# A change to a kernel

A Trainium2 kernel in Tile for eight cores. Each change is traced through the code before it is run; then its result is given, and at the end why.

## The inputs

From the reference program:

~~~python
kernel_name = 'mk_flamingo_gated_d1_seqx_r8_827809'
~~~

The reference program's inputs, by name, type and shape, before any split over the cores:

~~~text
x: bfloat16 [16, 256, 128]
ctx_1024: bfloat16 [16, 1601, 128]
g_xattn: bfloat16 [1]
g_ffn: bfloat16 [1]
L0_xattn_ln_g: bfloat16 [128]
L0_xattn_ln_b: bfloat16 [128]
L0_xattn_cln_g: bfloat16 [128]
L0_xattn_cln_b: bfloat16 [128]
L0_xattn_Wq: bfloat16 [128, 1024]
L0_xattn_Wkv: bfloat16 [128, 128]
L0_xattn_Wo: bfloat16 [1024, 128]
L0_xattn_Wff1: bfloat16 [128, 1024]
L0_xattn_Wff2: bfloat16 [512, 128]
L0_ffn_router_w: bfloat16 [8, 128]
L0_ffn_w1: bfloat16 [8, 128, 512]
L0_ffn_w2: bfloat16 [8, 512, 128]
~~~

## The kernel

This version passes the check below.

~~~python
from collections import deque
import concourse.bass as bass
import concourse.tile as tile
from concourse import mybir
from concourse.masks import make_identity
BF = mybir.dt.bfloat16
F32 = mybir.dt.float32
I32 = mybir.dt.int32
U32 = mybir.dt.uint32
AF = mybir.ActivationFunctionType
OP = mybir.AluOpType
AX = mybir.AxisListType
ET = mybir.EngineType
EPS = 1e-5
def input_shard_spec():
    c = ("core_a", "core_b", "hbm")
    return {"x": (c, None, None), "ctx_1024": (c, None, None)}
def kernel(tc, ins, outs):
    nc = tc.nc
    out = outs[0]
    V, A, G, PE = nc.vector, nc.scalar, nc.gpsimd, nc.tensor
    x, ctx = ins["x"], ins["ctx_1024"]
    with (
        tc.sbuf_pool(name="const", bufs=1) as cp,
        tc.sbuf_pool(name="work", bufs=2) as wp,
        tc.sbuf_pool(name="ptile", bufs=4) as ptp,
        tc.psum_pool(name="ps_s", bufs=2) as ps_s,
        tc.psum_pool(name="ps_o", bufs=2) as ps_o,
        tc.psum_pool(name="ps_m", bufs=2) as ps_m,
        tc.manual_schedule(engines={ET.PE, ET.Activation, ET.DVE, ET.Pool}),
    ):
        xs = cp.tile([128, 2, 2, 128], BF, name="xs")
        cx = cp.tile([128, 2, 12, 128], BF, name="cx")
        cxt = cp.tile([128, 128], BF, name="cxt")
        cxl = cp.tile([2, 128], BF, name="cxl")
        wq = cp.tile([128, 1024], BF, name="wq")
        wkk = cp.tile([128, 128], BF, name="wkk")
        wk2 = cp.tile([128, 128], BF, name="wk2")
        wo = cp.tile([128, 8, 128], BF, name="wo")
        wf1 = cp.tile([128, 1024], BF, name="wf1")
        wf2 = cp.tile([128, 4, 128], BF, name="wf2")
        rw = cp.tile([8, 128], BF, name="rw")
        w1 = cp.tile([128, 8, 512], BF, name="w1")
        w2 = cp.tile([128, 8, 4, 128], BF, name="w2")
        cvec = cp.tile([128, 4], BF, name="cvec")
        ident = cp.tile([128, 128], BF, name="ident")
        gg = cp.tile([128, 2], BF, name="gg")
        def cmain(b):
            return ctx[b, 0:1536, :].rearrange("(p t) d -> p t d", t=12)
        make_identity(nc, ident[:])
        nc.sync.dma_start(out=xs[:, 0], in_=x[0].rearrange("(j p) d -> p j d", j=2))
        nc.sync.dma_start(out=cx[:, 0, 0:4], in_=cmain(0)[:, 0:4])
        for i, n in enumerate(("ln_g", "ln_b", "cln_g", "cln_b")):
            nc.scalar.dma_start(out=cvec[:, i : i + 1], in_=ins["L0_xattn_" + n][:].rearrange("(p o) -> p o", o=1))
        nc.sync.dma_start(out=wkk[:, 0:128], in_=ins["L0_xattn_Wkv"][:, :])
        nc.sync.dma_start(out=wq[:], in_=ins["L0_xattn_Wq"][:, :])
        nc.sync.dma_start(out=cx[:, 0, 4:12], in_=cmain(0)[:, 4:12])
        for b in range(2):
            nc.sync.dma_start(out=cxt[b * 64 : (b + 1) * 64, :], in_=ctx[b, 1536:1600, :])
        nc.sync.dma_start(out=cxl[:], in_=ctx[:, 1600, :])
        nc.sync.dma_start(out=xs[:, 1], in_=x[1].rearrange("(j p) d -> p j d", j=2))
        nc.sync.dma_start(out=cx[:, 1], in_=cmain(1))
        G.dma_start(out=gg[:, 0:1], in_=ins["g_xattn"][:].partition_broadcast(128))
        G.dma_start(out=gg[:, 1:2], in_=ins["g_ffn"][:].partition_broadcast(128))
        nc.sync.dma_start(out=rw[:], in_=ins["L0_ffn_router_w"][:, :])
        nc.sync.dma_start(out=wf1[:], in_=ins["L0_xattn_Wff1"][:, :])
        nc.sync.dma_start(out=wo[:], in_=ins["L0_xattn_Wo"][:, :].rearrange("(c p) d -> p c d", p=128))
        nc.sync.dma_start(out=wf2[:], in_=ins["L0_xattn_Wff2"][:, :].rearrange("(c p) d -> p c d", p=128))
        nc.sync.dma_start(out=w1[:], in_=ins["L0_ffn_w1"][:, :, :].rearrange("e d h -> d e h"))
        for e in range(8):
            nc.sync.dma_start(out=w2[:, e], in_=ins["L0_ffn_w2"][e].rearrange("(c p) d -> p c d", p=128))
        cv32 = cp.tile([128, 4], F32, name="cv32")
        tg = cp.tile([128, 2], F32, name="tg")
        qT = cp.tile([128, 2, 2, 8, 128], BF, name="qT")
        kT = [cp.tile([128, 1536], BF, name=f"kT{b}") for b in range(2)]
        ktt = [cp.tile([128, 64], BF, name=f"ktt{b}") for b in range(2)]
        ktl = [cp.tile([128, 2], BF, name=f"ktl{b}") for b in range(2)]
        va = [cp.tile([128, 12, 65], BF, name=f"va{b}") for b in range(2)]
        vt = [cp.tile([128, 65], BF, name=f"vt{b}") for b in range(2)]
        vl = [cp.tile([128, 65], F32, name=f"vl{b}") for b in range(2)]
        iota = cp.tile([128, 8], F32, name="iota")
        for b in range(2):
            G.memset(va[b][:, :, 64:65], 1.0)
            G.memset(vt[b][:, 64:65], 1.0)
            G.memset(vl[b][:, 64:65], 1.0)
            G.memset(ktl[b][:], 0.0)
        for e in range(8):
            G.memset(iota[:, e : e + 1], float(e))
        def rsqrt(v, n, np_=128):
            y = wp.tile([128, n], F32, name="rs_y", tag=f"rs_y{n}", bufs=3)
            t = wp.tile([128, n], F32, name="rs_t", tag=f"rs_t{n}")
            V.tensor_scalar(out=y[:np_].bitcast(I32), in0=v.bitcast(I32), scalar1=-0.5, scalar2=1597463007.0, op0=OP.mult, op1=OP.add)
            for _ in range(2):
                V.scalar_tensor_tensor(out=t[:np_], in0=y[:np_], scalar=-0.5, in1=v, op0=OP.mult, op1=OP.mult)
                V.tensor_mul(t[:np_], t[:np_], y[:np_])
                V.scalar_tensor_tensor(out=y[:np_], in0=t[:np_], scalar=1.5, in1=y[:np_], op0=OP.add, op1=OP.mult)
            return y
        def ln_stats(srcs, np_=128, double=()):
            T = len(srcs)
            st = wp.tile([128, T, 6], F32, name="ln_st", tag=f"ln_st{T}")
            mv = wp.tile([128, T, 2], F32, name="ln_mv", tag=f"ln_mv{T}", bufs=3)
            vv = wp.tile([128, T], F32, name="ln_vv", tag=f"ln_vv{T}")
            for t, src in enumerate(srcs):
                V.bn_stats(st[:np_, t], src)
            for t in range(T):
                V.bn_aggr(mv[:np_, t], st[:np_, t])
            n2 = len(double)
            if n2:
                V.tensor_scalar(out=vv[:np_, 0:n2], in0=mv[:np_, 0:n2, 1], scalar1=1.0 + EPS, scalar2=EPS * EPS, op0=OP.mult, op1=OP.add)
            if n2 < T:
                V.tensor_scalar_add(vv[:np_, n2:T], mv[:np_, n2:T, 1], EPS)
            return mv, rsqrt(vv[:np_], T, np_)
        def ln_neg(mv, rs, T, np_=128):
            nm = wp.tile([128, T], F32, name="ln_nm", tag=f"ln_nm{T}")
            V.scalar_tensor_tensor(out=nm[:np_], in0=mv[:np_, :, 0], scalar=-1.0, in1=rs[:np_], op0=OP.mult, op1=OP.mult)
            return nm
        def ln_out(z, src, mv, rs, t, np_=128):
            V.tensor_scalar(out=z, in0=src, scalar1=mv[:np_, t, 0:1], scalar2=rs[:np_, t : t + 1], op0=OP.subtract, op1=OP.mult)
        def ln_out_pool(z, src, nm, rs, t, np_=128):
            G.tensor_scalar(out=z, in0=src, scalar1=rs[:np_, t : t + 1], scalar2=nm[:np_, t : t + 1], op0=OP.mult, op1=OP.add)
        def affine(eng, dst, src, k):
            if eng is A:
                A.activation(out=dst, in_=src, func=AF.Identity, scale=cv32[:, k : k + 1], bias=cv32[:, k + 1 : k + 2])
            else:
                V.tensor_scalar(out=dst, in0=src, scalar1=cv32[:, k : k + 1], scalar2=cv32[:, k + 1 : k + 2], op0=OP.mult, op1=OP.add)
        def copy(eng, dst, src):
            if eng is A:
                A.activation(out=dst, in_=src, func=AF.Copy)
            else:
                V.tensor_copy(dst, src)
        xnT = cp.tile([128, 2, 2, 128], BF, name="xnT")
        zx = [cp.tile([128, 2, 128], BF, name=f"zx{b}") for b in range(2)]
        zc = [cp.tile([128, 12, 128], BF, name=f"zc{b}") for b in range(2)]
        cnT = [cp.tile([128, 1536], BF, name=f"cnT{b}") for b in range(2)]
        def x_tr(b, j, eng=V):
            pt = ps_m.tile([128, 128], BF, name="pt", tag="m")
            PE.transpose(pt[:], zx[b][:, j], ident[:])
            affine(eng, xnT[:, b, j], pt[:], 0)
        def scaled(eng, dst, src):
            if eng is A:
                A.activation(out=dst, in_=src, func=AF.Copy, scale=0.125)
            else:
                V.tensor_scalar(out=dst, in0=src, scalar1=0.125, scalar2=None, op0=OP.mult)
        def q_proj(b, j, c, engs=(V,)):
            pq = ps_m.tile([128, 4, 128], F32, name="pq", tag="m")
            for i in range(4):
                cc = 4 * c + i
                PE.matmul(pq[:, i], lhsT=wq[:, cc * 128 : (cc + 1) * 128], rhs=xnT[:, b, j], start=True, stop=True)
            n = 4 // len(engs)
            for i, eng in enumerate(engs):
                scaled(eng, qT[:, b, j, 4 * c + i * n : 4 * c + (i + 1) * n], pq[:, i * n : (i + 1) * n])
        def kv_tr(b, t0, T, eng=V):
            pt = ps_m.tile([128, 4, 128], BF, name="pt4", tag="m")
            for t in range(T):
                PE.transpose(pt[:, t], zc[b][:, t0 + t], ident[:])
            affine(eng, cnT[b][:, t0 * 128 : (t0 + T) * 128], pt[:, 0:T].rearrange("p j t -> p (j t)"), 2)
        def k_mm(b, t0, T, eng=V):
            pk = ps_m.tile([128, 512], F32, name="pk", tag="m")
            PE.matmul(pk[:, 0 : T * 128], lhsT=wk2[:], rhs=cnT[b][:, t0 * 128 : (t0 + T) * 128], start=True, stop=True)
            copy(eng, kT[b][:, t0 * 128 : (t0 + T) * 128], pk[:, 0 : T * 128])
        def v_mm(b, t0, T, eng=V):
            pv = ps_m.tile([128, 4, 64], F32, name="pv", tag="m")
            for t in range(T):
                PE.matmul(pv[:, t], lhsT=cnT[b][:, (t0 + t) * 128 : (t0 + t + 1) * 128], rhs=wkk[:, 64:128], start=True, stop=True)
            copy(eng, va[b][:, t0 : t0 + T, 0:64], pv[:, 0:T])
        zt = cp.tile([128, 128], BF, name="zt")
        zl = cp.tile([2, 128], BF, name="zl")
        cnt = cp.tile([128, 2, 128], BF, name="cnt")
        cnl = cp.tile([128, 2, 128], BF, name="cnl")
        def tail_ln():
            mv, rs = ln_stats([cxt[:]])
            ln_out(zt[:], cxt[:], mv, rs, 0)
            mv, rs = ln_stats([cxl[:]], 2)
            ln_out(zl[:], cxl[:], mv, rs, 0, 2)
        def tail_tr():
            pt = ps_m.tile([128, 130], BF, name="ptt", tag="m")
            PE.transpose(pt[:, 0:128], zt[:], ident[:])
            PE.transpose(pt[:, 128:130], zl[:], ident[0:2, 0:2])
            for b in range(2):
                affine(V, cnt[:, b, 0:64], pt[:, b * 64 : (b + 1) * 64], 2)
                affine(V, cnl[:, b, 0:1], pt[:, 128 + b : 129 + b], 2)
                G.tensor_copy(cnt[:, b, 64:128], cnt[:, b, 0:64])
                G.tensor_copy(cnl[:, b, 1:128], cnl[:, b, 0:1].to_broadcast([128, 127]))
        def tail_mm(b):
            pk = ps_m.tile([128, 256], F32, name="pkt", tag="m")
            PE.matmul(pk[:, 0:64], lhsT=wk2[:], rhs=cnt[:, b, 0:64], start=True, stop=True)
            PE.matmul(pk[:, 64:65], lhsT=wk2[:], rhs=cnl[:, b, 0:1], start=True, stop=True)
            PE.matmul(pk[:, 128:192], lhsT=cnt[:, b, :], rhs=wkk[:, 64:128], start=True, stop=True)
            PE.matmul(pk[:, 192:256], lhsT=cnl[:, b, :], rhs=wkk[:, 64:128], start=True, stop=True)
            V.tensor_copy(ktt[b][:], pk[:, 0:64])
            V.tensor_copy(ktl[b][0:64, 0:1], pk[0:64, 64:65])
            V.tensor_copy(ktl[b][64:128, 1:2], pk[64:128, 64:65])
            V.tensor_copy(vt[b][:, 0:64], pk[:, 128:192])
            V.tensor_copy(vl[b][:, 0:64], pk[:, 192:256])
        oi = [cp.tile([128, 16, 65], F32, name=f"oi{i}") for i in range(2)]
        base = [cp.tile([128, 16, 65], F32, name=f"base{i}") for i in range(2)]
        on = [cp.tile([128, 16, 64], BF, name=f"on{q}") for q in range(4)]
        plast = [cp.tile([128, 16], F32, name=f"pl{q}") for q in range(4)]
        rec = cp.tile([128, 4, 16, 1], F32, name="rec")
        def qcols(q, c, half):
            return qT[64 * half : 64 * half + 64, q // 2, q % 2, 4 * c : 4 * c + 4, :].rearrange("p h t -> p (h t)")
        def heads(t, c, half):
            return t[:, 8 * c + half : 8 * c + half + 7 : 2]
        def p_last(q):
            ps = ps_m.tile([128, 16], F32, name="psl", tag="m")
            for h in range(8):
                PE.matmul(ps[:, 2 * h : 2 * h + 2], lhsT=qT[:, q // 2, q % 2, h, :], rhs=ktl[q // 2][:], start=True, stop=True)
            A.activation(out=plast[q][:], in_=ps[:], func=AF.Exp)
            bc = plast[q][:].rearrange("p (h o) -> p h o", o=1).to_broadcast([128, 16, 65])
            G.tensor_mul(base[q % 2][:], bc, vl[q // 2][:].rearrange("p (o d) -> p o d", o=1).to_broadcast([128, 16, 65]))
        def normalise(q, c, half, src):
            r = heads(rec[:, q], c, half)
            V.reciprocal(r, src[:, :, 64:65])
            V.tensor_mul(heads(on[q], c, half), src[:, :, 0:64], r.to_broadcast([128, 4, 64]))
        def finish_heads(q, c, os_):
            tmp = []
            for half in range(2):
                tmp.append(wp.tile([128, 4, 65], F32, name="otmp", bufs=4))
                V.tensor_add(tmp[half][:], heads(oi[q % 2], c, half), os_[half][:])
            for half in range(2):
                normalise(q, c, half, tmp[half])
        class Tail:
            def __init__(self, q, last):
                self.q, self.last = q, last
            def qk(self, s):
                kt = ktt[self.q // 2]
                for c in range(2):
                    for half in range(2):
                        PE.matmul(s[64 * c : 64 * c + 64, half * 512 : (half + 1) * 512], lhsT=kt[64 * half : 64 * half + 64, :], rhs=qcols(self.q, c, half), start=True, stop=True)
            def pv(self, p):
                q = self.q
                os_ = [[ps_o.tile([128, 4, 65], F32, name="o", tag="o") for _ in range(2)], [ps_m.tile([128, 4, 65], F32, name="om", tag="m") for _ in range(2)]]
                for half in range(2):
                    for i in range(4):
                        k = half * 4 + i
                        for c in range(2):
                            r = slice(64 * c, 64 * c + 64)
                            PE.matmul(os_[c][half][:, i], lhsT=p[r, k * 128 : (k + 1) * 128], rhs=vt[q // 2][r, :], start=i == 0, stop=True, skip_group_check=True)
                for c in range(2):
                    if self.last:
                        finish_heads(q, c, os_[c])
                    else:
                        for half in range(2):
                            V.tensor_add(heads(oi[q % 2], c, half), heads(base[q % 2], c, half), os_[c][half][:])
        class Main:
            def __init__(self, q, c, t, os_, tail_last):
                self.q, self.c, self.t, self.os, self.tail_last = q, c, t, os_, tail_last
            def qk(self, s):
                b = self.q // 2
                for half in range(2):
                    PE.matmul(s[:, half * 512 : (half + 1) * 512], lhsT=kT[b][64 * half : 64 * half + 64, self.t * 128 : (self.t + 1) * 128], rhs=qcols(self.q, self.c, half), start=True, stop=True)
            def pv(self, p):
                q, c, t = self.q, self.c, self.t
                if t == 0:
                    self.os.extend(ps_o.tile([128, 4, 65], F32, name="o", tag="o") for _ in range(2))
                for half in range(2):
                    o = self.os[half]
                    for i in range(4):
                        k = half * 4 + i
                        PE.matmul(o[:, i], lhsT=p[:, k * 128 : (k + 1) * 128], rhs=va[q // 2][:, t], start=t == 0 and i == 0, stop=t == 11, skip_group_check=True)
                if t == 11:
                    if self.tail_last:
                        for half in range(2):
                            V.tensor_add(heads(oi[q % 2], c, half), heads(base[q % 2], c, half), self.os[half][:])
                    else:
                        finish_heads(q, c, self.os)
        def quarter(q, tail_last=False):
            steps = []
            for c in range(2):
                os_ = []
                steps += [Main(q, c, t, os_, tail_last) for t in range(12)]
            return steps + [Tail(q, True)] if tail_last else [Tail(q, False)] + steps
        early, late = deque(), deque()
        def run_attention(steps):
            credit = 0.0
            ps = []
            n = len(steps)
            lim = 10**6
            for f in reversed(early):
                lim = min(lim, f[1])
                f[1] = lim
            ready = 0
            for i in range(n + 2):
                if i < n:
                    s = ps_s.tile([128, 1024], F32, name="s", tag="s")
                    steps[i].qk(s)
                    p = ptp.tile([128, 1024], BF, name="p", tag="p")
                    A.activation(out=p[:], in_=s[:], func=AF.Exp)
                    ps.append(p)
                if i >= 2:
                    steps[i - 2].pv(ps[i - 2])
                credit = min(credit + 230.0, 460.0)
                while early and (credit > 0 or early[0][1] <= i):
                    cost, due, _, fn = early.popleft()
                    fn()
                    credit -= cost
                while late and credit > 0 and i >= max(ready, late[0][1]):
                    cost, _, gap, fn = late.popleft()
                    fn()
                    credit -= cost
                    ready = i + gap
            while early:
                early.popleft()[3]()
            while late:
                late.popleft()[3]()
        def soon(cost, fn, due=10**6):
            early.append([cost, due, 0, fn])
        def later(cost, fn, gap=0, after=0):
            late.append([cost, after, gap, fn])
        aT = cp.tile([128, 4, 512], BF, name="aT")
        fft = [cp.tile([128, 512], F32, name=f"fft{c}") for c in range(2)]
        def ff_gate(c):
            pg = ps_m.tile([128, 512], F32, name="pg", tag="m")
            PE.matmul(pg[:], lhsT=wf1[:, 512 + c * 128 : 512 + (c + 1) * 128], rhs=xnT[:].rearrange("p b j t -> p (b j t)"), start=True, stop=True)
            t = fft[c % 2]
            A.activation(out=t[:], in_=pg[:], func=AF.Tanh, scale=0.5)
            V.scalar_tensor_tensor(out=t[:], in0=t[:], scalar=1.0, in1=pg[:], op0=OP.add, op1=OP.mult)
        def ff_h(c):
            ph = ps_m.tile([128, 512], F32, name="ph", tag="m")
            PE.matmul(ph[:], lhsT=wf1[:, c * 128 : (c + 1) * 128], rhs=xnT[:].rearrange("p b j t -> p (b j t)"), start=True, stop=True)
            V.scalar_tensor_tensor(out=aT[:, c], in0=fft[c % 2][:], scalar=0.5, in1=ph[:], op0=OP.mult, op1=OP.mult)
        x2 = cp.tile([128, 4, 128], F32, name="x2")
        zT = cp.tile([128, 4, 128], BF, name="zT")
        cw = cp.tile([128, 4, 8], F32, name="cw")
        wr = cp.tile([128, 8], BF, name="wr")
        oT = [cp.tile([128, 8, 128], BF, name=f"oT{q}") for q in range(2)]
        z2 = [cp.tile([128, 128], BF, name=f"z2{q}") for q in range(2)]
        def consts2():
            prw = ps_m.tile([128, 8], BF, name="prw", tag="m")
            PE.transpose(prw[:], rw[:], ident[0:8, 0:8])
            V.tensor_copy(wr[:], prw[:])
            A.activation(out=tg[:], in_=gg[:], func=AF.Tanh)
        def o_tr(q, g):
            pt = ps_m.tile([128, 4, 128], BF, name="pto", tag="m")
            for i in range(4):
                c = g * 4 + i
                PE.transpose(pt[:, i], on[q][:, 2 * c : 2 * c + 2, :].rearrange("p h d -> p (h d)"), ident[:])
            V.tensor_copy(oT[q % 2][:, g * 4 : (g + 1) * 4], pt[:])
        def o_proj(q):
            po = ps_m.tile([128, 128], F32, name="po", tag="m")
            for c in range(4):
                PE.matmul(po[:], lhsT=aT[:, c, q * 128 : (q + 1) * 128], rhs=wf2[:, c], start=c == 0, stop=False)
            for c in range(8):
                PE.matmul(po[:], lhsT=oT[q % 2][:, c], rhs=wo[:, c], start=False, stop=c == 7)
            V.scalar_tensor_tensor(out=x2[:, q], in0=po[:], scalar=tg[:, 0:1], in1=xs[:, q // 2, q % 2], op0=OP.mult, op1=OP.add)
        def x2_ln(q):
            mv, rs = ln_stats([x2[:, q]])
            ln_out(z2[q % 2][:], x2[:, q], mv, rs, 0)
        def z_tr(q):
            pt = ps_m.tile([128, 128], BF, name="ptz", tag="m")
            PE.transpose(pt[:], z2[q % 2][:], ident[:])
            V.tensor_copy(zT[:, q], pt[:])
        rt = {}
        def router_a(q):
            pr = ps_m.tile([128, 8], F32, name="pr", tag="m")
            lg = wp.tile([128, 8], F32, name="lg")
            mx = wp.tile([128, 8], F32, name="mx")
            ix = wp.tile([128, 8], U32, name="ix")
            fx = wp.tile([128, 8], F32, name="fx")
            e = wp.tile([128, 8], F32, name="re")
            t = wp.tile([128, 8], F32, name="rt")
            k = wp.tile([128, 8], F32, name="rk")
            sm = wp.tile([128, 4], F32, name="rsm")
            rt[q] = (lg, fx, e, t, k, sm)
            PE.matmul(pr[:], lhsT=zT[:, q], rhs=wr[:], start=True, stop=True)
            V.tensor_copy(lg[:], pr[:])
            V.max(mx[:], lg[:])
            V.max_index(ix[:], mx[:], lg[:])
            V.tensor_copy(fx[:], ix[:])
            V.tensor_scalar(out=lg[:], in0=lg[:], scalar1=mx[:, 0:1], scalar2=None, op0=OP.subtract)
        def router_b(q):
            lg, fx, e, t, k, sm = rt[q]
            A.activation(out=t[:], in_=lg[:], func=AF.Tanh, scale=0.5)
            V.tensor_scalar(out=e[:], in0=t[:], scalar1=-1.0, scalar2=1.0, op0=OP.mult, op1=OP.add)
            V.reciprocal(e[:], e[:])
            V.scalar_tensor_tensor(out=e[:], in0=t[:], scalar=1.0, in1=e[:], op0=OP.add, op1=OP.mult)
            V.tensor_scalar(out=k[:], in0=iota[:], scalar1=fx[:, 0:1], scalar2=None, op0=OP.is_equal)
            V.scalar_tensor_tensor(out=k[:], in0=iota[:], scalar=fx[:, 1:2], in1=k[:], op0=OP.is_equal, op1=OP.add)
            V.tensor_mul(t[:], k[:], e[:])
            V.tensor_reduce(out=sm[:, 0:1], in_=e[:], axis=AX.X, op=OP.add)
            V.tensor_reduce(out=sm[:, 1:2], in_=t[:], axis=AX.X, op=OP.add)
            V.scalar_tensor_tensor(out=sm[:, 2:3], in0=sm[:, 0:1], scalar=1e-9, in1=sm[:, 1:2], op0=OP.mult, op1=OP.add)
            V.reciprocal(sm[:, 3:4], sm[:, 2:3])
            V.tensor_scalar(out=cw[:, q], in0=t[:], scalar1=sm[:, 3:4], scalar2=tg[:, 1:2], op0=OP.mult, op1=OP.mult)
        def post(q, after):
            later(270, lambda: o_tr(q, 0), after=after)
            later(270, lambda: o_tr(q, 1), gap=1)
            later(800, lambda: o_proj(q), gap=1)
            later(0, lambda: x2_ln(q), gap=2)
            later(70, lambda: z_tr(q), gap=1)
            later(50, lambda: router_a(q), gap=2)
            later(0, lambda: router_b(q), gap=1)
        mine = [cp.tile([128, 128], BF, name=f"mine{q}") for q in range(4)]
        def moe(qs, between=()):
            n = len(qs)
            rhs = zT[:, qs[0] : qs[0] + n].rearrange("p q t -> p (q t)")
            per = 1 if n > 2 else 4 // n
            between = deque(between)
            pend = []
            def second(e, g):
                y = ps_o.tile([128, n, 128], F32, name="my", tag="o")
                for i in range(n):
                    for c in range(4):
                        PE.matmul(y[:, i], lhsT=g[:, c, i * 128 : (i + 1) * 128], rhs=w2[:, e, c], start=c == 0, stop=c == 3)
                for i in range(n):
                    dst = mine[qs[i]][:] if e == 7 else x2[:, qs[i]]
                    V.scalar_tensor_tensor(out=dst, in0=y[:, i], scalar=cw[:, qs[i], e : e + 1], in1=x2[:, qs[i]], op0=OP.mult, op1=OP.add)
            for e in range(8):
                g = wp.tile([128, 4, n * 128], BF, name="gl", tag=f"gl{n}", bufs=3)
                for hh in range(4 // (2 * per)) if per < 4 else range(1):
                    s = ps_s.tile([128, 2, 512], F32, name="mh", tag="s")
                    for bank in range(2 if per < 4 else 1):
                        for i in range(per):
                            c = (hh * 2 + bank) * per + i
                            PE.matmul(s[:, bank, i * n * 128 : (i + 1) * n * 128], lhsT=w1[:, e, c * 128 : (c + 1) * 128], rhs=rhs, start=True, stop=True)
                    if per == 4:
                        A.activation(out=g[:].rearrange("p c t -> p (c t)"), in_=s[:, 0], func=AF.Gelu)
                    else:
                        A.activation(out=g[:, hh * 2 * per : (hh + 1) * 2 * per].rearrange("p (k c) t -> p k (c t)", k=2), in_=s[:, :, 0 : per * n * 128], func=AF.Gelu)
                pend.append((e, g))
                if len(pend) > 1:
                    second(*pend.pop(0))
                if between:
                    between.popleft()()
            second(*pend.pop(0))
            while between:
                between.popleft()()
        def gather(q):
            every = cp.tile([128, 8, 128], BF, name=f"every{q}")
            with tc.collective(replica_groups=[list(range(8))], shared_outs=[every[:]], sems=1) as cc:
                (recv,) = cc.sems
                cc.remote_dma_broadcast_einops(every[:], mine[q][:], remote_sem=recv, repeat="R p f -> S p R f")
                cc.wait_inc(recv, 16, acquire=[every[:]])
            b, j = q // 2, q % 2
            dst = out[:, :, :].rearrange("(r b) (j p) d -> b j p r d", b=2, j=2)
            nc.sync.dma_start(out=dst[b, j], in_=every[:])
        first = [xs[:, 0, 0], xs[:, 0, 1]] + [cx[:, 0, t] for t in range(4)]
        mv, rs = ln_stats(first, double=(0, 1))
        V.tensor_copy(cv32[:], cvec[:])
        ln_out(zx[0][:, 0], xs[:, 0, 0], mv, rs, 0)
        ln_out(zc[0][:, 0], cx[:, 0, 0], mv, rs, 2)
        ln_out(zc[0][:, 1], cx[:, 0, 1], mv, rs, 3)
        nm = ln_neg(mv, rs, 6)
        for t in (2, 3):
            ln_out_pool(zc[0][:, t], cx[:, 0, t], nm, rs, t + 2)
        ln_out_pool(zx[0][:, 1], xs[:, 0, 1], nm, rs, 1)
        A.activation(out=wk2[:, 0:64], in_=wkk[:, 0:64], func=AF.Copy)
        A.activation(out=wk2[:, 64:128], in_=wkk[:, 0:64], func=AF.Copy)
        x_tr(0, 0, A)
        kv_tr(0, 0, 2, V)
        q_proj(0, 0, 0, (A, V))
        k_mm(0, 0, 2, V)
        kv_tr(0, 2, 2, A)
        v_mm(0, 0, 2, V)
        def ctx_ln(b, t0, T, npool):
            srcs = [cx[:, b, t0 + t] for t in range(T)]
            mv, rs = ln_stats(srcs)
            if npool:
                nm = ln_neg(mv, rs, T)
            for t in range(T):
                if t >= T - npool:
                    ln_out_pool(zc[b][:, t0 + t], srcs[t], nm, rs, t)
                else:
                    ln_out(zc[b][:, t0 + t], srcs[t], mv, rs, t)
        def kv_group(b, t0, d):
            soon(270, lambda: kv_tr(b, t0, 4), due=d)
            soon(270, lambda: k_mm(b, t0, 4), due=d + 1)
            soon(140, lambda: v_mm(b, t0, 4), due=d + 2)
        soon(200, lambda: k_mm(0, 2, 2), due=0)
        soon(0, lambda: ctx_ln(0, 4, 4, 2), due=0)
        soon(70, lambda: v_mm(0, 2, 2), due=1)
        kv_group(0, 4, 1)
        soon(0, lambda: ctx_ln(0, 8, 4, 2), due=3)
        kv_group(0, 8, 5)
        soon(70, lambda: x_tr(0, 1), due=8)
        soon(270, lambda: q_proj(0, 0, 1), due=8)
        soon(0, tail_ln, due=8)
        soon(140, tail_tr, due=9)
        soon(140, lambda: tail_mm(0), due=10)
        soon(100, lambda: p_last(0), due=11)
        for c in range(2):
            soon(270, lambda c=c: q_proj(0, 1, c), due=15 + c)
        def x1_ln():
            mv, rs = ln_stats([xs[:, 1, 0], xs[:, 1, 1]], double=(0, 1))
            for j in range(2):
                ln_out(zx[1][:, j], xs[:, 1, j], mv, rs, j)
        soon(0, x1_ln)
        for j in range(2):
            soon(70, lambda j=j: x_tr(1, j))
        soon(100, lambda: p_last(1), due=26)
        for g in range(3):
            soon(0, lambda g=g: ctx_ln(1, 4 * g, 4, 2), due=29 + 4 * g)
            kv_group(1, 4 * g, 31 + 4 * g)
        soon(140, lambda: tail_mm(1), due=43)
        soon(20, consts2, due=44)
        for c in range(2):
            soon(270, lambda c=c: q_proj(1, 0, c), due=45 + c)
        soon(100, lambda: p_last(2), due=51)
        for c in range(2):
            soon(270, lambda c=c: q_proj(1, 1, c), due=60 + c)
        soon(100, lambda: p_last(3), due=76)
        for c in range(4):
            later(270, lambda c=c: ff_gate(c), after=53)
            later(270, lambda c=c: ff_h(c))
        post(0, 54)
        post(1, 56)
        post(2, 79)
        run_attention(quarter(0, True) + quarter(1) + quarter(2) + quarter(3))
        moe([0, 1, 2], between=[lambda: (o_tr(3, 0), o_tr(3, 1)), lambda: (o_proj(3), x2_ln(3)), lambda: None, lambda: z_tr(3), lambda: router_a(3), lambda: router_b(3)])
        for q in range(3):
            gather(q)
        moe([3])
        gather(3)
~~~

## The check

Each version is built for the chip and then run in the instruction-level simulator with its race detector on. The run must end, and the outputs must be finite and agree with the reference within bounds. A version can fail by a data race, a semaphore race, a deadlock, NaN or inf, wrong values, a read of memory that it has not written, or a refusal by the build. The simulator fills memory that was never written with NaN and refuses most reads of bytes that still belong to an earlier tile. Tile gives a tile its slot at its first write; tiles of one tag take their slots in the order in which the code first writes them, while other ready work may be reordered; a deadlock over slots is found when the kernel is built.

## Change 1, to the kernel above

~~~diff
--- before.py
+++ after.py
@@ -86,38 +86,20 @@
             G.memset(ktl[b][:], 0.0)
         for e in range(8):
             G.memset(iota[:, e : e + 1], float(e))
-        def rsqrt(v, n, np_=128):
-            y = wp.tile([128, n], F32, name="rs_y", tag=f"rs_y{n}", bufs=3)
-            t = wp.tile([128, n], F32, name="rs_t", tag=f"rs_t{n}")
-            V.tensor_scalar(out=y[:np_].bitcast(I32), in0=v.bitcast(I32), scalar1=-0.5, scalar2=1597463007.0, op0=OP.mult, op1=OP.add)
-            for _ in range(2):
-                V.scalar_tensor_tensor(out=t[:np_], in0=y[:np_], scalar=-0.5, in1=v, op0=OP.mult, op1=OP.mult)
-                V.tensor_mul(t[:np_], t[:np_], y[:np_])
-                V.scalar_tensor_tensor(out=y[:np_], in0=t[:np_], scalar=1.5, in1=y[:np_], op0=OP.add, op1=OP.mult)
-            return y
-        def ln_stats(srcs, np_=128, double=()):
+        def ln_stats(srcs, np_=128, eps=EPS):
             T = len(srcs)
             st = wp.tile([128, T, 6], F32, name="ln_st", tag=f"ln_st{T}")
-            mv = wp.tile([128, T, 2], F32, name="ln_mv", tag=f"ln_mv{T}", bufs=3)
-            vv = wp.tile([128, T], F32, name="ln_vv", tag=f"ln_vv{T}")
+            mv = wp.tile([128, T, 2], F32, name="ln_mv", tag=f"ln_mv{T}", bufs=4)
+            rs = wp.tile([128, T], F32, name="ln_rs", tag=f"ln_rs{T}", bufs=4)
             for t, src in enumerate(srcs):
                 V.bn_stats(st[:np_, t], src)
             for t in range(T):
                 V.bn_aggr(mv[:np_, t], st[:np_, t])
-            n2 = len(double)
-            if n2:
-                V.tensor_scalar(out=vv[:np_, 0:n2], in0=mv[:np_, 0:n2, 1], scalar1=1.0 + EPS, scalar2=EPS * EPS, op0=OP.mult, op1=OP.add)
-            if n2 < T:
-                V.tensor_scalar_add(vv[:np_, n2:T], mv[:np_, n2:T, 1], EPS)
-            return mv, rsqrt(vv[:np_], T, np_)
-        def ln_neg(mv, rs, T, np_=128):
-            nm = wp.tile([128, T], F32, name="ln_nm", tag=f"ln_nm{T}")
-            V.scalar_tensor_tensor(out=nm[:np_], in0=mv[:np_, :, 0], scalar=-1.0, in1=rs[:np_], op0=OP.mult, op1=OP.mult)
-            return nm
-        def ln_out(z, src, mv, rs, t, np_=128):
-            V.tensor_scalar(out=z, in0=src, scalar1=mv[:np_, t, 0:1], scalar2=rs[:np_, t : t + 1], op0=OP.subtract, op1=OP.mult)
-        def ln_out_pool(z, src, nm, rs, t, np_=128):
-            G.tensor_scalar(out=z, in0=src, scalar1=rs[:np_, t : t + 1], scalar2=nm[:np_, t : t + 1], op0=OP.mult, op1=OP.add)
+            G.tensor_scalar(out=rs[:np_], in0=mv[:np_, :, 1], scalar1=eps, scalar2=-0.5, op0=OP.add, op1=OP.pow)
+            return mv, rs
+        def ln_out(eng, z, src, st, t, np_=128):
+            mv, rs = st
+            eng.tensor_scalar(out=z, in0=src, scalar1=mv[:np_, t, 0:1], scalar2=rs[:np_, t : t + 1], op0=OP.subtract, op1=OP.mult)
         def affine(eng, dst, src, k):
             if eng is A:
                 A.activation(out=dst, in_=src, func=AF.Identity, scale=cv32[:, k : k + 1], bias=cv32[:, k + 1 : k + 2])
@@ -128,6 +110,7 @@
                 A.activation(out=dst, in_=src, func=AF.Copy)
             else:
                 V.tensor_copy(dst, src)
+        stats = {}
         xnT = cp.tile([128, 2, 2, 128], BF, name="xnT")
         zx = [cp.tile([128, 2, 128], BF, name=f"zx{b}") for b in range(2)]
         zc = [cp.tile([128, 12, 128], BF, name=f"zc{b}") for b in range(2)]
@@ -168,10 +151,11 @@
         cnt = cp.tile([128, 2, 128], BF, name="cnt")
         cnl = cp.tile([128, 2, 128], BF, name="cnl")
         def tail_ln():
-            mv, rs = ln_stats([cxt[:]])
-            ln_out(zt[:], cxt[:], mv, rs, 0)
-            mv, rs = ln_stats([cxl[:]], 2)
-            ln_out(zl[:], cxl[:], mv, rs, 0, 2)
+            stats["t"] = ln_stats([cxt[:]])
+            stats["l"] = ln_stats([cxl[:]], 2)
+        def tail_out():
+            ln_out(V, zt[:], cxt[:], stats["t"], 0)
+            ln_out(V, zl[:], cxl[:], stats["l"], 0, 2)
         def tail_tr():
             pt = ps_m.tile([128, 130], BF, name="ptt", tag="m")
             PE.transpose(pt[:, 0:128], zt[:], ident[:])
@@ -261,7 +245,11 @@
                 if t == 11:
                     if self.tail_last:
                         for half in range(2):
-                            V.tensor_add(heads(oi[q % 2], c, half), heads(base[q % 2], c, half), self.os[half][:])
+                            dst = heads(oi[q % 2], c, half)
+                            if c == 0:
+                                V.tensor_copy(dst, self.os[half][:])
+                            else:
+                                V.tensor_add(dst, heads(base[q % 2], c, half), self.os[half][:])
                     else:
                         finish_heads(q, c, self.os)
         def quarter(q, tail_last=False):
@@ -270,16 +258,12 @@
                 os_ = []
                 steps += [Main(q, c, t, os_, tail_last) for t in range(12)]
             return steps + [Tail(q, True)] if tail_last else [Tail(q, False)] + steps
-        early, late = deque(), deque()
+        table = {}
+        def at(i, fn):
+            table.setdefault(i, []).append(fn)
         def run_attention(steps):
-            credit = 0.0
             ps = []
             n = len(steps)
-            lim = 10**6
-            for f in reversed(early):
-                lim = min(lim, f[1])
-                f[1] = lim
-            ready = 0
             for i in range(n + 2):
                 if i < n:
                     s = ps_s.tile([128, 1024], F32, name="s", tag="s")
@@ -289,24 +273,9 @@
                     ps.append(p)
                 if i >= 2:
                     steps[i - 2].pv(ps[i - 2])
-                credit = min(credit + 230.0, 460.0)
-                while early and (credit > 0 or early[0][1] <= i):
-                    cost, due, _, fn = early.popleft()
+                for fn in table.pop(i, ()):
                     fn()
-                    credit -= cost
-                while late and credit > 0 and i >= max(ready, late[0][1]):
-                    cost, _, gap, fn = late.popleft()
-                    fn()
-                    credit -= cost
-                    ready = i + gap
-            while early:
-                early.popleft()[3]()
-            while late:
-                late.popleft()[3]()
-        def soon(cost, fn, due=10**6):
-            early.append([cost, due, 0, fn])
-        def later(cost, fn, gap=0, after=0):
-            late.append([cost, after, gap, fn])
+            assert not table
         aT = cp.tile([128, 4, 512], BF, name="aT")
         fft = [cp.tile([128, 512], F32, name=f"fft{c}") for c in range(2)]
         def ff_gate(c):
@@ -344,8 +313,9 @@
                 PE.matmul(po[:], lhsT=oT[q % 2][:, c], rhs=wo[:, c], start=False, stop=c == 7)
             V.scalar_tensor_tensor(out=x2[:, q], in0=po[:], scalar=tg[:, 0:1], in1=xs[:, q // 2, q % 2], op0=OP.mult, op1=OP.add)
         def x2_ln(q):
-            mv, rs = ln_stats([x2[:, q]])
-            ln_out(z2[q % 2][:], x2[:, q], mv, rs, 0)
+            stats[q] = ln_stats([x2[:, q]])
+        def x2_out(q):
+            ln_out(V, z2[q % 2][:], x2[:, q], stats[q], 0)
         def z_tr(q):
             pt = ps_m.tile([128, 128], BF, name="ptz", tag="m")
             PE.transpose(pt[:], z2[q % 2][:], ident[:])
@@ -382,14 +352,15 @@
             V.scalar_tensor_tensor(out=sm[:, 2:3], in0=sm[:, 0:1], scalar=1e-9, in1=sm[:, 1:2], op0=OP.mult, op1=OP.add)
             V.reciprocal(sm[:, 3:4], sm[:, 2:3])
             V.tensor_scalar(out=cw[:, q], in0=t[:], scalar1=sm[:, 3:4], scalar2=tg[:, 1:2], op0=OP.mult, op1=OP.mult)
-        def post(q, after):
-            later(270, lambda: o_tr(q, 0), after=after)
-            later(270, lambda: o_tr(q, 1), gap=1)
-            later(800, lambda: o_proj(q), gap=1)
-            later(0, lambda: x2_ln(q), gap=2)
-            later(70, lambda: z_tr(q), gap=1)
-            later(50, lambda: router_a(q), gap=2)
-            later(0, lambda: router_b(q), gap=1)
+        def post(q, i):
+            at(i, lambda: o_tr(q, 0))
+            at(i + 1, lambda: o_tr(q, 1))
+            at(i + 2, lambda: o_proj(q))
+            at(i + 3, lambda: x2_ln(q))
+            at(i + 4, lambda: x2_out(q))
+            at(i + 6, lambda: z_tr(q))
+            at(i + 7, lambda: router_a(q))
+            at(i + 9, lambda: router_b(q))
         mine = [cp.tile([128, 128], BF, name=f"mine{q}") for q in range(4)]
         def moe(qs, between=()):
             n = len(qs)
@@ -434,16 +405,21 @@
             b, j = q // 2, q % 2
             dst = out[:, :, :].rearrange("(r b) (j p) d -> b j p r d", b=2, j=2)
             nc.sync.dma_start(out=dst[b, j], in_=every[:])
-        first = [xs[:, 0, 0], xs[:, 0, 1]] + [cx[:, 0, t] for t in range(4)]
-        mv, rs = ln_stats(first, double=(0, 1))
-        V.tensor_copy(cv32[:], cvec[:])
-        ln_out(zx[0][:, 0], xs[:, 0, 0], mv, rs, 0)
-        ln_out(zc[0][:, 0], cx[:, 0, 0], mv, rs, 2)
-        ln_out(zc[0][:, 1], cx[:, 0, 1], mv, rs, 3)
-        nm = ln_neg(mv, rs, 6)
-        for t in (2, 3):
-            ln_out_pool(zc[0][:, t], cx[:, 0, t], nm, rs, t + 2)
-        ln_out_pool(zx[0][:, 1], xs[:, 0, 1], nm, rs, 1)
+        EPS2 = EPS * EPS / (1.0 + EPS)
+        def ctx_stats(b, t0, T):
+            stats[b, t0] = ln_stats([cx[:, b, t0 + t] for t in range(T)])
+        def ctx_out(b, t0, engs):
+            for t, eng in enumerate(engs):
+                ln_out(eng, zc[b][:, t0 + t], cx[:, b, t0 + t], stats[b, t0], t)
+        stx = ln_stats([xs[:, 0, 0], xs[:, 0, 1]], eps=EPS2)
+        ctx_stats(0, 0, 2)
+        ln_out(V, zx[0][:, 0], xs[:, 0, 0], stx, 0)
+        ctx_stats(0, 2, 2)
+        V.tensor_scalar(out=cv32[:, 0:1], in0=cvec[:, 0:1], scalar1=(1.0 + EPS) ** -0.5, scalar2=None, op0=OP.mult)
+        V.tensor_copy(cv32[:, 1:4], cvec[:, 1:4])
+        ctx_out(0, 0, (V, V))
+        ctx_out(0, 2, (G, G))
+        ln_out(G, zx[0][:, 1], xs[:, 0, 1], stx, 1)
         A.activation(out=wk2[:, 0:64], in_=wkk[:, 0:64], func=AF.Copy)
         A.activation(out=wk2[:, 64:128], in_=wkk[:, 0:64], func=AF.Copy)
         x_tr(0, 0, A)
@@ -452,61 +428,56 @@
         k_mm(0, 0, 2, V)
         kv_tr(0, 2, 2, A)
         v_mm(0, 0, 2, V)
-        def ctx_ln(b, t0, T, npool):
-            srcs = [cx[:, b, t0 + t] for t in range(T)]
-            mv, rs = ln_stats(srcs)
-            if npool:
-                nm = ln_neg(mv, rs, T)
-            for t in range(T):
-                if t >= T - npool:
-                    ln_out_pool(zc[b][:, t0 + t], srcs[t], nm, rs, t)
-                else:
-                    ln_out(zc[b][:, t0 + t], srcs[t], mv, rs, t)
-        def kv_group(b, t0, d):
-            soon(270, lambda: kv_tr(b, t0, 4), due=d)
-            soon(270, lambda: k_mm(b, t0, 4), due=d + 1)
-            soon(140, lambda: v_mm(b, t0, 4), due=d + 2)
-        soon(200, lambda: k_mm(0, 2, 2), due=0)
-        soon(0, lambda: ctx_ln(0, 4, 4, 2), due=0)
-        soon(70, lambda: v_mm(0, 2, 2), due=1)
-        kv_group(0, 4, 1)
-        soon(0, lambda: ctx_ln(0, 8, 4, 2), due=3)
-        kv_group(0, 8, 5)
-        soon(70, lambda: x_tr(0, 1), due=8)
-        soon(270, lambda: q_proj(0, 0, 1), due=8)
-        soon(0, tail_ln, due=8)
-        soon(140, tail_tr, due=9)
-        soon(140, lambda: tail_mm(0), due=10)
-        soon(100, lambda: p_last(0), due=11)
+        def kv_group(b, t0, i):
+            at(i, lambda: kv_tr(b, t0, 4))
+            at(i + 1, lambda: k_mm(b, t0, 4))
+            at(i + 2, lambda: v_mm(b, t0, 4))
+        at(0, lambda: k_mm(0, 2, 2))
+        at(0, lambda: ctx_stats(0, 4, 4))
+        at(1, lambda: v_mm(0, 2, 2))
+        at(1, lambda: ctx_out(0, 4, (V, V, G, G)))
+        kv_group(0, 4, 2)
+        at(3, lambda: ctx_stats(0, 8, 4))
+        at(4, lambda: ctx_out(0, 8, (V, V, G, G)))
+        kv_group(0, 8, 6)
+        at(9, lambda: q_proj(0, 0, 1))
+        at(10, tail_ln)
+        at(12, tail_out)
+        at(14, tail_tr)
+        at(16, lambda: tail_mm(0))
+        at(18, lambda: p_last(0))
+        at(19, lambda: [G.tensor_add(heads(oi[0], 0, half), heads(oi[0], 0, half), heads(base[0], 0, half)) for half in range(2)])
+        at(17, lambda: x_tr(0, 1))
         for c in range(2):
-            soon(270, lambda c=c: q_proj(0, 1, c), due=15 + c)
-        def x1_ln():
-            mv, rs = ln_stats([xs[:, 1, 0], xs[:, 1, 1]], double=(0, 1))
+            at(20 + c, lambda c=c: q_proj(0, 1, c))
+        at(23, lambda: p_last(1))
+        def x1_stats():
+            stats["x"] = ln_stats([xs[:, 1, 0], xs[:, 1, 1]], eps=EPS2)
+        def x1_out():
             for j in range(2):
-                ln_out(zx[1][:, j], xs[:, 1, j], mv, rs, j)
-        soon(0, x1_ln)
-        for j in range(2):
-            soon(70, lambda j=j: x_tr(1, j))
-        soon(100, lambda: p_last(1), due=26)
+                ln_out(V, zx[1][:, j], xs[:, 1, j], stats["x"], j)
+        at(15, x1_stats)
+        at(22, x1_out)
+        at(28, lambda: [x_tr(1, j) for j in range(2)])
         for g in range(3):
-            soon(0, lambda g=g: ctx_ln(1, 4 * g, 4, 2), due=29 + 4 * g)
-            kv_group(1, 4 * g, 31 + 4 * g)
-        soon(140, lambda: tail_mm(1), due=43)
-        soon(20, consts2, due=44)
+            at(27 + 4 * g, lambda g=g: ctx_stats(1, 4 * g, 4))
+            at(29 + 4 * g, lambda g=g: ctx_out(1, 4 * g, (V, V, G, G)))
+            kv_group(1, 4 * g, 32 + 4 * g)
+        at(43, lambda: tail_mm(1))
+        at(44, consts2)
         for c in range(2):
-            soon(270, lambda c=c: q_proj(1, 0, c), due=45 + c)
-        soon(100, lambda: p_last(2), due=51)
-        for c in range(2):
-            soon(270, lambda c=c: q_proj(1, 1, c), due=60 + c)
-        soon(100, lambda: p_last(3), due=76)
+            at(45 + c, lambda c=c: q_proj(1, 0, c))
+            at(58 + c, lambda c=c: q_proj(1, 1, c))
+        at(48, lambda: p_last(2))
+        at(61, lambda: p_last(3))
         for c in range(4):
-            later(270, lambda c=c: ff_gate(c), after=53)
-            later(270, lambda c=c: ff_h(c))
-        post(0, 54)
-        post(1, 56)
-        post(2, 79)
+            at(49 + 2 * c, lambda c=c: ff_gate(c))
+            at(50 + 2 * c, lambda c=c: ff_h(c))
+        post(0, 60)
+        post(1, 68)
+        post(2, 80)
         run_attention(quarter(0, True) + quarter(1) + quarter(2) + quarter(3))
-        moe([0, 1, 2], between=[lambda: (o_tr(3, 0), o_tr(3, 1)), lambda: (o_proj(3), x2_ln(3)), lambda: None, lambda: z_tr(3), lambda: router_a(3), lambda: router_b(3)])
+        moe([0, 1, 2], between=[lambda: (o_tr(3, 0), o_tr(3, 1)), lambda: (o_proj(3), x2_ln(3)), lambda: x2_out(3), lambda: z_tr(3), lambda: router_a(3), lambda: router_b(3)])
         for q in range(3):
             gather(q)
         moe([3])
~~~

### Trace

1. The diff by hunk.
 - `rsqrt`, `ln_neg`, `ln_out_pool` go. `ln_stats` now takes `eps`, allocates `ln_rs{T}` and `ln_mv{T}` with bufs=4, and has one Pool `add`/`pow` instruction.
 - `ln_out` takes an engine. A Python dict `stats` carries tiles between calls.
 - `tail_ln` splits off `tail_out`; `x2_ln` splits off `x2_out`.
 - `Main.pv` with `tail_last`: for c=0 a copy into `oi`, for c=1 the add of `base` as before.
 - The `early`/`late` queues become `table`, indexed by step.
 - The prologue has three statistics groups of T=2 and a scaled `cv32[:, 0:1]`.
 - All side work gets fixed steps, with a Pool add into `oi[0]` at step 19. In `moe`, `x2_out(3)` takes the empty slot.

2. Double normalisation: does the new algebra agree? Before, vv = v(1+e)+e², rs = vv^-0.5. That equals (1+e)^-0.5 · (v + e²/(1+e))^-0.5. `EPS2 = EPS * EPS / (1.0 + EPS)` gives the second factor. The first is put in `cv32[:, 0:1]`, which only `affine(..., 0)` in `x_tr` uses as scale. Both x batches (`stx`, `stats["x"]`) use EPS2. Context and tail use columns 2 and 3, which `cv32[:, 1:4]` copies unscaled along with column 1. All four columns are written before `x_tr(0, 0, A)`. The factors agree.

3. The Pool instruction `G.tensor_scalar(out=rs[:np_], in0=mv[:np_, :, 1], scalar1=eps, scalar2=-0.5, op0=OP.add, op1=OP.pow)`. All operands are SBUF fp32, shapes [np_, T] on both sides, immediates fp32. The Trainium skill does not say which engine has `pow`; nothing printed contradicts Pool. The base v+eps is positive, since variance is at least 0 and eps is 1e-10 or 1e-5, so no NaN arises from the power. For `cxl`, np_=2 restricts both sides to the rows that `bn_aggr` wrote.

4. `ln_out` on G: source bf16 SBUF, two [P,1] fp32 pointer scalars, subtract then mult. The previous Pool form also had two fp32 pointers, and both share a dtype. No PSUM operand appears, which matters because the Trainium skill's PSUM page bars Pool from it. `rs` crosses from Pool to Vector, but it is a tile, so the dependency tracker emits the wait.

5. Slots of the longer-lived statistics: can a reuse wait on a later reader? T=2: `stx`, (0,0), (0,2), and "x" at step 15, four tiles for four slots. T=4: allocations at 0, 3, 27, 31, 35; the fifth takes the slot of (0,4), last read at step 1. T=1: "t" and "l" at 10, read at 12; x2 at 63, 71, 83 and in `moe`, each consumed one call later. The fifth (q=2, 83) reuses "t", finished long before. `ln_st` dies inside its call. No cycle.

6. Order of producers and consumers in quarter 0. Step i issues qk(i), then pv(i-2), then the table.
 - t=2 scores at i=2: `k_mm(0, 2, 2)` at 0; pv at 4, `v_mm` at 1.
 - t=4 scores at 4: kv_tr at 2 (its `zc` from `ctx_out` at 1), k_mm at 3, v_mm at 4 before pv at 6.
 - t=8 scores at 8: kv_tr 6, k_mm 7, v_mm 8, pv at 10; `zc` written at 4.
 - c=1 begins at index 12: `q_proj(0, 0, 1)` at 9.
 - Tail(0) index 24: `tail_mm(0)` at 16, after tail_out 12 and tail_tr 14.

7. The split addition to `oi[0]`. Index 11 (c=0, t=11) has pv at i=13 and copies `self.os[half]` into eight heads. `base[0]` is first written by `p_last(0)` at 18. Would c=0 miss the addition? At 19 the Pool adds `heads(base[0], 0, half)` for both halves, all 65 columns, so the denominator column gets its term too. c=1 ends at index 23, pv at 25, after 18. Tail(0).pv at 26 reads `oi[0]` after both. The in-place Pool add has the same pattern for in0 and out; the earlier write of `oi` is Vector's and of `base` Pool's on the same partitions, both tracked as tiles. Is c==0 with `tail_last` reached by another quarter? Only quarter 0 passes True, so no addition is lost or doubled.

8. Quarters 1 to 3, indexes 25–49, 50–74, 75–99.
 - Tail(1) scores at 25: `x_tr(0, 1)` 17, q_proj 20 and 21. Its pv at 27 reads `base[1]`, written at 23.
 - Tail(2) scores at 50: x1_out 22, x_tr 28, q_proj 45 and 46, tail_mm(1) 43. pv at 52 reads `base[0]` from `p_last(2)` at 48; quarter 0 last read that buffer at 25.
 - Main of quarter 2 from 51: last group kv_tr 40, k_mm 41, v_mm 42; its `zc` at 37.
 - Tail(3) scores at 75: q_proj 58 and 59; `p_last(3)` at 61 overwrites `base[1]`, last read at 27; pv at 77.
 Each read has its writer earlier in the program.

9. Feed-forward and post. `ff_gate(c)` at 49+2c, `ff_h(c)` at 50+2c, so c=2 rewrites `fft[0]` at 53 after its reader at 50. `aT` is complete at 56; `o_proj(0)` is at 62. `on[1]` is complete at pv 51 and read at 68; `on[2]` at 76, read at 80. `tg` and `wr` come at 44. Router tiles live from 67 to 69, 75 to 77, 87 to 89. `oT[0]` rewritten at 80 after 62. `z2[0]` rewritten at 84 after 66.

10. Loop end: n=100, so i reaches 101; the largest key is 89, so `assert not table` holds. Keys of `stats` (tuples, ints, strings) do not collide. In `moe`, `x2_ln(3)` precedes `x2_out(3)` and `z_tr(3)`.

11. PSUM tag "m", two slots. Does the reordering nest two held tiles with a third? Every helper allocates one tile and drains it inside its call; Tail.pv holds two and drains them with Vector reads already in program order. The next tile waits only on earlier instructions. Closed.

12. The riskiest new access is the Pool addition into `oi[0]`, closed by its place at step 19 between `p_last(0)` at 18 and Tail pv at 26. What remains open is only the acceptance of `pow` on Pool, with nothing printed against it. The forecast is a pass.

Verdict before the run: it passes the check (chance of passing: 86 in 100).

### Result

The version was refused by the build.

~~~text
AssertionError: tensor_scalar on nc.gpsimd: op0=add and op1=pow must each be one of bypass, add, subtract, mult, max, min, is_equal, is_gt, is_ge, is_le, is_lt, the Pool engine's TENSOR_SCALAR op set (neuron-cc: NCC_IXCG966 "Instruction engine check failed (Pool)"; a bit-vector op pair is a Vector-engine-only form there, NCC_IBIR766). not_equal and the bit-vector ops run on nc.vector.tensor_scalar; divide, pow, mod and abs_max on neither engine's tensor_scalar
~~~

## Trying a fix

The build refuses the one new Pool instruction in `ln_stats`: `G.tensor_scalar(... op0=OP.add, op1=OP.pow)`. The message names that pair, lists the Pool operations without `pow`, and adds that `pow` runs on neither engine's `tensor_scalar`, so exchanging `G` for `V` would be refused too. Steps 3 and 12 of the trace left this acceptance open and forecast a pass. The change set it off by deleting `rsqrt`; every statistics group now depends on this line, and no other printed line uses `pow`. A repair has to supply (variance + eps)^-0.5 in `rs` from accepted operations. The integer seed and two Newton rounds of the passing kernel do so on Vector, with the same operand forms. Placed inside `ln_stats`, they serve all groups and leave `eps`, the stored tiles and the step table as changed.

~~~diff
--- before.py
+++ after.py
@@ -96,5 +96,12 @@
             for t in range(T):
                 V.bn_aggr(mv[:np_, t], st[:np_, t])
-            G.tensor_scalar(out=rs[:np_], in0=mv[:np_, :, 1], scalar1=eps, scalar2=-0.5, op0=OP.add, op1=OP.pow)
+            vv = wp.tile([128, T], F32, name="ln_vv", tag=f"ln_vv{T}")
+            h = wp.tile([128, T], F32, name="rs_t", tag=f"rs_t{T}")
+            V.tensor_scalar_add(vv[:np_], mv[:np_, :, 1], eps)
+            V.tensor_scalar(out=rs[:np_].bitcast(I32), in0=vv[:np_].bitcast(I32), scalar1=-0.5, scalar2=1597463007.0, op0=OP.mult, op1=OP.add)
+            for _ in range(2):
+                V.scalar_tensor_tensor(out=h[:np_], in0=rs[:np_], scalar=-0.5, in1=vv[:np_], op0=OP.mult, op1=OP.mult)
+                V.tensor_mul(h[:np_], h[:np_], rs[:np_])
+                V.scalar_tensor_tensor(out=rs[:np_], in0=h[:np_], scalar=1.5, in1=rs[:np_], op0=OP.add, op1=OP.mult)
             return mv, rs
         def ln_out(eng, z, src, st, t, np_=128):
~~~

No `pow` remains, and each new instruction has a form that the passing kernel used. The two scratch tags per T die inside the call; for T of 1, 2 and 4 their four slots hold at most 16 bytes of data each per partition. Later Pool reads of `rs` wait through its tile. The remaining risks are a second fault that the refusal hid, such as the strided Pool addition into `oi[0]`, and slightly different rounding near a router tie. Both look small. Chance of passing: 89 in 100.

The patched version passed the check.

The patched version passed the check, which confirms that `pow` in `ln_stats` was the fault and that no second one stood behind it, the Pool addition into `oi[0]` included; it was not run on a chip. The patch cures the fault for the check. It gives up the change's move of this arithmetic to Pool: one Pool instruction becomes eight Vector instructions per statistics group. The fixed steps and the split outputs stay.

## Why change 1 failed

The deciding rule comes from the message: an operation that an engine's `tensor_scalar` does not offer is refused while the kernel is being built; the message ties this to the op alone and names no dtype, shape or value. Before the change these lines were protected because `rsqrt` reached the power -0.5 with only `mult` and `add`, on Vector, and the Pool normalisation in `ln_out_pool` used the same two operations.

On a chip. The build refuses this version, so no program exists and nothing reaches a chip.

The trace in hindsight. Step 3 reached the exact line and checked dtype, shape and the sign of the base. On the engine it rested on "nothing printed contradicts Pool", which treats the absence of a rule as permission. The printed text could have raised the suspicion: the passing kernel computed its reciprocal square root by bit seed and refinement, and its Pool `tensor_scalar` used only mult and add. Those lines hint at the limit; the message gives the op list. Step 12 named the op as the only open item, yet ranked the `oi[0]` addition as riskiest and gave 86. The patched version keeps that addition and passes.

Step 5 holds on the slots: with four T=1 buffers, "t", "l", q=0 and q=1 fill them, so q=2 does reuse "t", as stated. The tile for q=3 in `moe`, which reuses "l", is listed there without its slot. That is harmless, since "l" was last read at step 12 of the schedule.

To carry over. When a change gives an engine's `tensor_scalar` an op that the kernel did not use there before, check op0 and op1 each against that engine's op set: `pow` is refused in `tensor_scalar` on both Pool and Vector, while a seed and refinement rounds built from `mult` and `add` are accepted on Vector.
